# Attention phase: the non-edge mask moves from an identity matmul on the TensorEngine to a ScalarE write that seeds the score banks before accumulation

A Trainium2 kernel in raw Bass, reviewed for correctness before it was run.

## The reference

~~~python
import numpy as np
import jax
import jax.numpy as jnp
def _softmax(x, axis=-1):
    return jax.nn.softmax(x, axis=axis)
def _gelu(x):
    return jax.nn.gelu(x, approximate=True)
def _silu(x):
    return jax.nn.silu(x)
def _sigmoid(x):
    return jax.nn.sigmoid(x)
def _layernorm(x, axis=-1, eps=1e-5):
    m = jnp.mean(x, axis=axis, keepdims=True)
    v = jnp.var(x, axis=axis, keepdims=True)
    return (x - m) / jnp.sqrt(v + eps)
def _scatter_add(tgt, idx, src, axis=0):
    return tgt.at[idx].add(src)
def _segment_sum(src, seg, n):
    return jax.ops.segment_sum(src, seg, n)
kernel_name = 'mk_adj_resnorm_d2_adj_512_242202'
def setup_inputs(seed: int = 0):
    np.random.seed(seed)
    _w = jnp.asarray
    def _rec_inputs():
        import jax
        import jax.numpy as jnp
        _gk = jax.random.key(seed)
        x = -0.0005207 + 1.001 * jax.random.normal(jax.random.fold_in(_gk, 1), (4096, 512), jnp.float32)
        _w = (1.0 + jnp.arange(4096, dtype=jnp.float32)) ** -0.5
        _w = _w / _w.mean()
        _pij = jnp.clip(0.0078125 * _w[:, None] * _w[None, :], 0.0, 1.0)
        _a = jax.random.uniform(jax.random.fold_in(_gk, 2), (4096, 4096)) < _pij
        _af = _a.astype(jnp.float32)
        adj = _af
        return x, adj
    x, adj = _rec_inputs()
    def _L0_gnn_setup():
        import jax, jax.numpy as jnp
        import numpy as np
        NHEADS = 8
        OUT_FEATURES = 64
        ALPHA = 0.2
        NEG_INF = -10000000000.0
        key = jax.random.key(seed)
        k1, k2, k3, k4, k5 = jax.random.split(key, 5)
        n, in_f = (4096, 512)
        x = jax.random.normal(k1, (n, in_f), dtype=jnp.float32)
        adj = (jax.random.uniform(k2, (n, n)) < 0.01).astype(jnp.float32)
        weight = jax.random.normal(k3, (in_f, NHEADS * OUT_FEATURES), dtype=jnp.float32) * (1.0 / np.sqrt(in_f))
        linear_i = jax.random.normal(k4, (1, NHEADS, OUT_FEATURES), dtype=jnp.float32) * 0.1
        linear_j = jax.random.normal(k5, (1, NHEADS, OUT_FEATURES), dtype=jnp.float32) * 0.1
        return {'x': x, 'adj': adj, 'weight': weight, 'linear_i': linear_i, 'linear_j': linear_j}
    _L0_gnn_all = _L0_gnn_setup()
    _L0_gnn_in = {k: v for k, v in _L0_gnn_all.items() if k in ('weight', 'linear_i', 'linear_j', )}
    del _L0_gnn_all
    def _L1_gnn_setup():
        import jax, jax.numpy as jnp
        import numpy as np
        N = 4096
        INPUT_DIM = 512
        KEY_DIM = 64
        OUT_DIM = 512
        N_HEADS = 8
        IDENTITY_BIAS = 0.01
        MASK_VAL = 1e+16
        def _xavier(key, shape, gain=np.sqrt(2.0)):
            std = gain * np.sqrt(2.0 / (shape[-2] + shape[-1]))
            return jax.random.normal(key, shape, dtype=jnp.float32) * np.float32(std)
        key = jax.random.key(seed)
        kx, ka, kk, kq, kv, ko = jax.random.split(key, 6)
        node_matrix = jax.random.normal(kx, (N, INPUT_DIM), dtype=jnp.float32)
        adjacency_matrix = jax.random.bernoulli(ka, 0.01, (N, N)).astype(jnp.float32)
        Wks = _xavier(kk, (N_HEADS, INPUT_DIM, KEY_DIM))
        Wqs = _xavier(kq, (N_HEADS, INPUT_DIM, KEY_DIM))
        Wvs = _xavier(kv, (N_HEADS, INPUT_DIM, KEY_DIM))
        Wo = _xavier(ko, (N_HEADS, KEY_DIM, OUT_DIM))
        return {'node_matrix': node_matrix, 'adjacency_matrix': adjacency_matrix, 'Wks': Wks, 'Wqs': Wqs, 'Wvs': Wvs, 'Wo': Wo}
    _L1_gnn_all = _L1_gnn_setup()
    _L1_gnn_in = {k: v for k, v in _L1_gnn_all.items() if k in ('Wks', 'Wqs', 'Wvs', 'Wo', )}
    del _L1_gnn_all
    return {
        "x": x,
        "adj": adj,
        "L0_gnn_weight": _L0_gnn_in["weight"],
        "L0_gnn_linear_i": _L0_gnn_in["linear_i"],
        "L0_gnn_linear_j": _L0_gnn_in["linear_j"],
        "L1_gnn_Wks": _L1_gnn_in["Wks"],
        "L1_gnn_Wqs": _L1_gnn_in["Wqs"],
        "L1_gnn_Wvs": _L1_gnn_in["Wvs"],
        "L1_gnn_Wo": _L1_gnn_in["Wo"],
    }
def reference(x, adj, L0_gnn_weight, L0_gnn_linear_i, L0_gnn_linear_j, L1_gnn_Wks, L1_gnn_Wqs, L1_gnn_Wvs, L1_gnn_Wo):
    import jax
    import jax.numpy as jnp
    def _L0_gnn_ref(x, adj, weight, linear_i, linear_j):
        import jax, jax.numpy as jnp
        import numpy as np
        NHEADS = 8
        OUT_FEATURES = 64
        ALPHA = 0.2
        NEG_INF = -10000000000.0
        n = x.shape[0]
        wh = (x @ weight).reshape(n, NHEADS, OUT_FEATURES)
        awh_i = (wh * linear_i).sum(axis=2)
        awh_j = (wh * linear_j).sum(axis=2)
        e = jax.nn.leaky_relu(awh_i[:, None, :] + awh_j[None, :, :], negative_slope=ALPHA)
        e = e + ((1.0 - adj) * NEG_INF)[:, :, None]
        a = jax.nn.softmax(e, axis=1)
        out = jnp.einsum('ijh,jhf->ihf', a, wh)
        return out.reshape(n, NHEADS * OUT_FEATURES)
    def _L1_gnn_ref(node_matrix, adjacency_matrix, Wks, Wqs, Wvs, Wo):
        import jax, jax.numpy as jnp
        import numpy as np
        N = 4096
        INPUT_DIM = 512
        KEY_DIM = 64
        OUT_DIM = 512
        N_HEADS = 8
        IDENTITY_BIAS = 0.01
        MASK_VAL = 1e+16
        def _xavier(key, shape, gain=np.sqrt(2.0)):
            std = gain * np.sqrt(2.0 / (shape[-2] + shape[-1]))
            return jax.random.normal(key, shape, dtype=jnp.float32) * np.float32(std)
        n = node_matrix.shape[0]
        kd = Wks.shape[-1]
        eye = jnp.eye(n, dtype=node_matrix.dtype)
        adj = jnp.maximum(adjacency_matrix, eye)
        q = jnp.einsum('nd,hdk->hnk', node_matrix, Wqs)
        k = jnp.einsum('nd,hdk->hnk', node_matrix, Wks)
        v = jnp.einsum('nd,hdk->hnk', node_matrix, Wvs)
        scores = jnp.einsum('hqk,hmk->hqm', q, k) * kd ** (-0.5)
        scores = scores + IDENTITY_BIAS * eye - MASK_VAL * (1.0 - adj)
        att = jax.nn.softmax(scores, axis=-1)
        return jnp.einsum('hqm,hmk,hko->qo', att, v, Wo)
    x = _layernorm(x + _L0_gnn_ref(x, adj, L0_gnn_weight, L0_gnn_linear_i, L0_gnn_linear_j), axis=-1)
    x = _layernorm(x + _L1_gnn_ref(x, adj, L1_gnn_Wks, L1_gnn_Wqs, L1_gnn_Wvs, L1_gnn_Wo), axis=-1)
    return x
_drawn_inputs = setup_inputs
def setup_inputs(seed=0):
    import zlib
    import numpy as np
    out = dict(_drawn_inputs(seed))
    spreads = {}
    factors = {}
    for name, (base, spread) in spreads.items():
        noise = np.random.default_rng([zlib.crc32(name.encode()), seed]).standard_normal(out[name].shape)
        drawn = base * np.exp(spread * noise) if base else spread * noise
        out[name] = jnp.asarray(drawn.astype(out[name].dtype))
    for name, factor in factors.items():
        out[name] = (out[name] * factor).astype(out[name].dtype)
    return out
~~~

## The kernel before

This version passed the check below.

Parts that the change does not touch are left out, as marked.

~~~python
import math
from contextlib import ExitStack
import numpy as np
import concourse.bass as bass
from concourse import mybir
F32 = mybir.dt.float32
BF16 = mybir.dt.bfloat16
I32 = mybir.dt.int32
U16 = mybir.dt.uint16
F16 = mybir.dt.float16
ALU = mybir.AluOpType
ACT = mybir.ActivationFunctionType
X = mybir.AxisListType.X
ds = bass.ds
P = 128
N = 4096
D = 512
H = 8
F = D // H
KB = D // P
NT = N // P
CW = 512
C = N // CW
TC = CW // P
U = C * H
PIECES = N // CW
VG = 2 * F + 2
VA = 2 * F + 1
BIG = 2.0 ** 56
STEEP = 2.0 ** 60
VSCALE = 4096.0
PSHIFT = 8.0 * 25 * math.log(2.0)
HALVE = 2.0 ** -5
UPPER = 2.0 ** 16
SLOPE = 0.2
EPS = 1e-5
IDENTITY_BIAS = 0.01
# ... lines 38 to 48 left out
class Space:
    def __init__(self, nc, ctx, tag):
        self.nc, self.ctx, self.tag = nc, ctx, tag
    def sb(self, name, shape, dt):
        return self.ctx.enter_context(self.nc.sbuf_tensor(f"{self.tag}_{name}", shape, dt))
    def ps(self, name, shape, dt):
        return self.ctx.enter_context(self.nc.psum_tensor(f"{self.tag}_{name}", shape, dt))
    def sem(self, name):
        return self.ctx.enter_context(self.nc.semaphore(f"{self.tag}_{name}"))
def make_constants(nc, k):
    with ExitStack() as ctx:
        s = Space(nc, ctx, "c")
        made = s.sem("made")
        block = ctx.enter_context(nc.Block())
        @block.gpsimd
        def _(pool):
            nc.gpsimd.memset(k.identf[:], 0.0).then_inc(made, 1)
            pool.wait_ge(made, 1)
            nc.gpsimd.affine_select(out=k.identf[:], in_=k.identf[:], compare_op=ALU.not_equal, fill=1.0, base=0,
                                    pattern=[[-1, P]], channel_multiplier=1).then_inc(made, 1)
            nc.gpsimd.memset(k.negblk[:], -1.0).then_inc(made, 1)
            pool.wait_ge(made, 3)
            nc.gpsimd.affine_select(out=k.negblk[:], in_=k.negblk[:], compare_op=ALU.is_ge, fill=0.0, base=0,
                                    pattern=[[1, CW]], channel_multiplier=-P).then_inc(made, 1)
            pool.wait_ge(made, 4)
            nc.gpsimd.affine_select(out=k.negblk[:], in_=k.negblk[:], compare_op=ALU.is_ge, fill=0.0, base=P - 1,
                                    pattern=[[-1, CW]], channel_multiplier=P).then_inc(made, 1)
            pool.wait_ge(made, 5)
        @block.vector
        def _(dve):
            dve.wait_ge(made, 2)
            hi = float(np.float16(8 * IDENTITY_BIAS))
            nc.vector.tensor_copy(k.identb[:], k.identf[:])
            nc.vector.tensor_copy(k.identh[:], k.identf[:])
            nc.vector.tensor_scalar(k.negbig[:], k.identf[:], -BIG / 2, None, ALU.mult)
            nc.vector.tensor_scalar(k.bias_hi[:], k.identf[:], hi, None, ALU.mult)
            nc.vector.tensor_scalar(k.bias_lo[:], k.identf[:], 8 * IDENTITY_BIAS - hi, None, ALU.mult)
            nc.vector.tensor_scalar(k.offdiag[:], k.identf[:], -1.0, 1.0, ALU.mult, ALU.add)
            nc.vector.memset(k.ones[:], 1.0)
def project_gat(nc, k, x, weight, linear_i, linear_j, scr):
    with ExitStack() as ctx:
        s = Space(nc, ctx, "a")
        w = s.sb("w", [P, KB, D], F32)
        lin = s.sb("lin", [P, 2, D], F32)
        wl = s.sb("wl", [P, D], F32)
        w2 = s.sb("w2", [P, KB, 2 * H], F32)
        xs = s.sb("xs", [P, 2, TC, D], F32)
        xT = s.sb("xT", [P, 2, KB, CW], F32)
        wh = s.sb("wh", [P, NT, D], F32)
        aij = s.sb("aij", [P, NT, 2 * H], F32)
        aT = s.sb("aT", [2 * H, N], F32)
        top = s.sb("top", [P, 1], F32)
        topT = s.sb("topT", [2 * H, 1], F32)
        turned = s.ps("turned", [P, 2, D], F32)
        ps_wh = s.ps("ps_wh", [P, 2, D], F32)
        ps_a = s.ps("ps_a", [P, 2, 512], F32)
# ... lines 105 to 131 left out
        def _(pe):
            def chunk(i, b):
                c = 2 * i + b
                pe.wait_ge(loaded_x[b], 16 * (i + 1))
                for t in range(TC):
                    pe.wait_ge(t_copied, TC * c + t + 1)
                    for kb in range(KB):
                        mm = pe.transpose(turned[:, t % 2, kb * P:(kb + 1) * P], xs[:, b, t, kb * P:(kb + 1) * P], k.identf[:])
                    mm.then_inc(t_done, 1)
                pe.wait_ge(t_copied, TC * (c + 1) + 2)
                for t in range(TC):
# ... lines 143 to 145 left out
                    for kb in range(KB):
                        mm = pe.matmul(ps_a[:, t % 2, 0:2 * H], xT[:, b, kb, t * P:(t + 1) * P], w2[:, kb, :],
                                       start=kb == 0, stop=kb == KB - 1)
                    mm.then_inc(wh_done, 1)
                pe.wait_ge(aT_copied, c + 1)
                for kb in range(KB):
                    mm = pe.matmul(ps_aT[:, 0, :], w2[:, kb, :], xT[:, b, kb, :], start=kb == 0, stop=kb == KB - 1)
                mm.then_inc(aT_done, 1)
            pe.wait_ge(loaded_w, 48)
            pe.wait_ge(folded, 1)
# ... lines 156 to 159 left out
            for t in range(NT):
                mm = pe.matmul(ps_wh[:, 0, :], k.ones[:], wh[:, t, :], start=t == 0, stop=t == NT - 1)
            mm.then_inc(sum_done, 1)
        @block.vector
        def _(dve):
# ... lines 165 to 182 left out
            nc.vector.tensor_reduce(top[:], wh[:].rearrange("p t d -> p (t d)"), X, ALU.max,
                                    apply_absolute_value=True).then_inc(topped, 1)
            dve.wait_ge(aT_copied, C + 1)
            nc.vector.tensor_reduce(topT[:], aT[:], X, ALU.max).then_inc(topped, 1)
            dve.wait_ge(sum_done, 1)
            nc.vector.tensor_scalar(k.mean_wh[:], ps_wh[:, 0, :], 1.0 / N, None, ALU.mult)
            dve.wait_ge(wh_copied, 2 * NT + 3)
            nc.vector.tensor_copy(k.a_i[:], aij[:, :, 0:H])
# ... lines 191 to 204 left out
def build_tables(nc, k, adj, scr):
    with ExitStack() as ctx:
# ... lines 207 to 235 left out
        G = C * C
# ... lines 237 to 291 left out
        def _(dve):
# ... lines 293 to 306 left out
            link(nc.vector.tensor_tensor(t2[:], t2[:], k.row_factors[:, :, :, 0], ALU.subtract))
            nc.vector.tensor_scalar(steep[:], k.a_j[:].rearrange("p t h -> p h t"), STEEP, None, ALU.mult).then_inc(ready, 1)
            dve.wait_ge(exped, 4)
            link(nc.vector.tensor_scalar(vf[:], vf[:], VSCALE, None, ALU.mult))
            odd = vf[:, 1].rearrange("p (a t) h -> p a t h", t=4)[:, :, 2:4, :]
# ... lines 312 to 316 left out
            with dve.Fori(0, NT // 2) as i:
                for b in range(4):
# ... lines 319 to 322 left out
                    dve.wait_ge(row_out[b % 2], 16 * (2 * i + b // 2 + 1))
                    nc.vector.tensor_scalar(rowm[:, b % 2], stage[:, b], BIG, -BIG, ALU.mult, ALU.add).then_inc(masked, 1)
                for b in range(2):
                    t = 2 * i + b
# ... lines 327 to 337 left out
        def _(act):
# ... lines 339 to 342 left out
            act.wait_ge(chain, 4)
            nc.scalar.activation(vf[:, 0], shift[:], ACT.Exp).then_inc(exped, 1)
            nc.scalar.activation(vf[:, 1], shift[:], ACT.Exp, scale=SLOPE).then_inc(exped, 1)
            act.wait_ge(chain, 9)
            nc.scalar.activation(k.row_factors[:, :, :, 0], t1[:], ACT.Exp).then_inc(exped, 1)
            nc.scalar.activation(k.row_factors[:, :, :, 1], t2[:], ACT.Exp).then_inc(exped, 1)
            act.wait_ge(ready, 2)
            with act.Fori(0, NT // 2) as i:
# ... lines 351 to 364 left out
        def _(pe):
            pe.sem_inc(copied, 2)
            with pe.Fori(0, G // 4) as i:
                for b in range(4):
# ... lines 369 to 371 left out
                    for jt in range(TC):
                        for it in range(TC):
                            mm = pe.transpose(turned[:, b % 2, jt, it * P:(it + 1) * P],
                                              none[:, b % 2, it, jt * P:(jt + 1) * P], k.identb[:])
                    mm.then_inc(t_done, 1)
def gat(nc, k, x, scr):
    PAIRS = NT // 2
    RING = 8
    with ExitStack() as ctx:
# ... lines 381 to 414 left out
        def _(sp):
# ... lines 416 to 421 left out
            def load_piece(at, g):
                sp.dma_start(strip[:, g * TC:(g + 1) * TC, :], strip_v[:, g, :, ds(at, CW)]).then_inc(strip_in[g], 16)
            def chunk(c, last):
                after = (c + 1) * CW if isinstance(c, int) else sp.snap((c + 1) * CW)
# ... lines 426 to 470 left out
        def _(dve):
            link = Chain(dve, chain)
            EVAC = 3
# ... lines 474 to 485 left out
            def end_chunk(c):
                link(nc.vector.tensor_scalar(lone[:], den[:], 0.0, None, ALU.is_equal))
                link(nc.vector.tensor_tensor(den[:], den[:], lone[:], ALU.add))
                link(nc.vector.reciprocal(den[:], den[:]))
                nc.vector.tensor_scalar(rden[:], den[:], k.top_wh[:, 0:1], None, ALU.mult).then_inc(den_ready, 1)
            def norm_chunk(c):
                dve.wait_ge(y_ready, c + 1)
# ... lines 493 to 500 left out
            def chunk(c, first):
                n = H * EVAC + 3 + 2
                link.at((c - 1) * n + (H - 1) * EVAC if not first else 0)
                for h in range(H):
                    for j in range(PAIRS):
                        p = PAIRS * (c * H + h) + j
                        if h == 0 and j % 2 == 0:
                            dve.wait_ge(strip_in[j // 2], 16 * (c + 1))
                        dve.wait_ge(stepped, p + 1)
                        if j % 2 == 0:
# ... lines 511 to 533 left out
        def _(pe):
            pe.sem_inc(multiplied, RING)
            def unit(u, i, b):
                for j in range(PAIRS):
# ... lines 538 to 540 left out
                    for t in range(2):
                        for it in range(TC):
# ... lines 543 to 547 left out
                            for edges, lo, hi in products:
                                mm = pe.matmul(acc[:, b, it, lo:hi], edges, vals[:, b, 2 * j + t, lo:hi],
                                               start=j == 0 and t == 0 and lo == 0, stop=j == PAIRS - 1 and t == 1,
                                               skip_group_check=True)
                    mm.then_inc(multiplied, 1)
            unit(0, 0, 0)
            unit(1, 0, 1)
# ... lines 555 to 558 left out
        @block.gpsimd
        def _(pool):
            def chunk(c, first):
                pool.wait_ge(den_ready, c + 1)
                if not first:
                    pool.wait_ge(y_normed, c)
                    pool.wait_ge(y_out, 16 * c)
                nc.gpsimd.tensor_tensor(y[:].rearrange("p t (h f) -> p (t h) f", f=F), num[:].rearrange("p t h f -> p (t h) f"),
                                        rden[:].rearrange("p t h -> p (t h)").unsqueeze(2).to_broadcast([P, TC * H, F]),
                                        ALU.mult).then_inc(pchain, 1)
                for t in range(TC):
                    nc.gpsimd.tensor_tensor(y2[:, t, :].rearrange("p (h f) -> p h f", f=F),
                                            lone[:, t, :].unsqueeze(2).to_broadcast([P, H, F]),
                                            k.mean_wh[:].rearrange("p (h f) -> p h f", f=F), ALU.mult).then_inc(pchain, 1)
                pool.wait_ge(pchain, (TC + 2) * c + TC + 1)
                pool.sem_inc(summed, 1)
                nc.gpsimd.tensor_tensor(y[:], y[:], y2[:], ALU.add).then_inc(pchain, 1)
                pool.wait_ge(pchain, (TC + 2) * (c + 1))
                pool.wait_ge(x_in, 16 * (c + 1))
                nc.gpsimd.tensor_tensor(y2[:], y[:], xs[:], ALU.add).then_inc(y_ready, 1)
                pool.wait_ge(y_ready, c + 1)
                pool.sem_inc(x_used, 1)
                pool.dma_start(y_v[:, ds(c * TC, TC), :], y2[:]).then_inc(y_out, 16)
            chunk(0, True)
            with pool.Fori(1, C) as c:
                chunk(c, False)
            pool.wait_ge(y_out, 16 * C)
def project_heads(nc, k, Wks, Wqs, Wvs, scr):
    with ExitStack() as ctx:
# ... lines 588 to 612 left out
        GROUPS = 2 * KB + TC
# ... lines 614 to 654 left out
        def _(dve):
            link = Chain(dve, chain)
            link(nc.vector.tensor_scalar(tmp[:], k.stats[:, :, 1], EPS, None, ALU.add))
            dve.wait_ge(rooted, 1)
            link(nc.vector.reciprocal(rstd[:], root[:]))
# ... lines 660 to 689 left out
        def _(pe):
# ... lines 691 to 694 left out
            with pe.Fori(0, C // 2) as i:
                for b in range(2):
                    c = 2 * i + b
                    for t in range(TC):
                        pe.wait_ge(normed, TC * c + t + 1)
                        pe.wait_ge(t_copied, TC * c + t + 1)
                        for kb in range(KB):
                            mm = pe.transpose(turned[:, t % 2, kb * P:(kb + 1) * P], x1[:, b, t, kb * P:(kb + 1) * P], k.identf[:])
                        mm.then_inc(t_done, 1)
                    pe.wait_ge(t_copied, TC * (c + 1) + 2)
                    for g in range(GROUPS):
                        pe.wait_ge(low, GROUPS * c + g + 1)
                        for kb in range(KB):
                            if g < 2 * KB:
                                w, fb = (wq, wk)[g // KB], g % KB
                                mm = pe.matmul(ps[:, g % 4, :], w[:, kb, 2 * fb:2 * fb + 2, :].rearrange("p h f -> p (h f)"), xT[:, kb, :],
                                               start=kb == 0, stop=kb == KB - 1)
                            else:
                                t = g - 2 * KB
                                mm = pe.matmul(ps[:, g % 4, :], xT[:, kb, t * P:(t + 1) * P], wv[:, kb].rearrange("p h f -> p (h f)"),
                                               start=kb == 0, stop=kb == KB - 1)
                        mm.then_inc(done, 1)
        @block.scalar
        def _(act):
# ... lines 719 to 725 left out
            with act.Fori(0, C // 2) as i:
                for b in range(2):
                    c = 2 * i + b
                    for g in range(GROUPS):
                        act.wait_ge(done, GROUPS * c + g + 2)
                        if g < KB:
                            act.wait_ge(out[g % 4], 96 * c + 64)
                            nc.scalar.copy(hi[:, g % 4, :], ps[:, g % 4, :]).then_inc(high, 1)
                        elif g < 2 * KB:
                            act.wait_ge(out[g % 4], 96 * c + 64 + 32)
                            nc.scalar.copy(hi[:, g % 4, :], ps[:, g % 4, :]).then_inc(high, 1)
# ... lines 737 to 741 left out
def attend(nc, k, scr):
    WIDE = 2 * CW
    STEPS, ERING, SLOTS, TILES, LAG = NT // 2, 4, 3, TC * N // WIDE, 3
    ROWS_B = F + TC
    VW = VA + F + 1
    share = [2] + [1] * 6 + [2] + [1] * 6 + [0, 0]
    assert sum(share) == TILES and len(share) == STEPS
    with ExitStack() as ctx:
        s = Space(nc, ctx, "m")
        kA = s.sb("kA", [P, SLOTS, N], F16)
        kB = s.sb("kB", [P, SLOTS, N], F16)
        qA = s.sb("qA", [P, SLOTS, CW], F16)
        qB = s.sb("qB", [P, SLOTS, CW], F16)
        v = s.sb("v", [P, SLOTS, NT, VA], F16)
        strip = s.sb("strip", [P, NT, CW], BF16)
        rows = s.sb("rows", [P, TC, N], BF16)
        junk = s.sb("junk", [P, 2, WIDE], BF16)
        most = s.sb("most", [P, TC, N // WIDE], F32)
        cmax = s.sb("cmax", [P, TC], F32)
        whole = s.sb("whole", [P, 2, WIDE], I32)
        halves = s.sb("halves", [P, ERING, WIDE, 2], F16)
        got = s.sb("got", [P, 2, 2 * VW], F32)
        num = s.sb("num", [P, TC, F], F32)
        den = s.sb("den", [P, TC, 1], F32)
        rden = s.sb("rden", [P, TC, 1], F32)
        o = s.sb("o", [P, TC, F], F32)
        scores = s.ps("scores", [P, 2, 2 * CW], F32)
        rough = s.ps("rough", [P, 2, CW], F32)
        acc = s.ps("acc", [P, 2, CW], F32)
        unit_in = [s.sem(f"unit_in{b}") for b in range(SLOTS)]
        strip_in = [s.sem(f"strip_in{g}") for g in range(PIECES)]
        rows_in = [s.sem(f"rows_in{g}") for g in range(PIECES)]
        ones_in, strip_fixed, rows_fixed = s.sem("ones_in"), s.sem("strip_fixed"), s.sem("rows_fixed")
        rough_done, max_taken, max_ready, max_turned = s.sem("rough_done"), s.sem("max_taken"), s.sem("max_ready"), s.sem("max_turned")
        scored, exped, split, multiplied = s.sem("scored"), s.sem("exped"), s.sem("split"), s.sem("multiplied")
        copied, got_used, chain, o_ready = s.sem("copied"), s.sem("got_used"), s.sem("chain"), s.sem("o_ready")
        o_out, passed, passed_p, passed_v = (s.sem(n) for n in ("o_out", "passed", "passed_p", "passed_v"))
        block = ctx.enter_context(nc.Block())
        strip_v = scr.no_edge_T.rearrange("(g t p) i -> p g t i", p=P, g=PIECES)
        rows_v = scr.row_mask.rearrange("(n p) m -> p n m", p=P)
        o_v = scr.o.rearrange("(n p) d -> p n d", p=P)
        TAKEN = TILES + 1
        @block.sync
        def _(sp):
            def place(u):
                c, h = (u >> 3) & (C - 1), u & (H - 1)
                where = (c * CW, h * F, c * TC, h)
                return where if isinstance(u, int) else tuple(sp.snap(w) for w in where)
            def load_unit(where, b):
                at, hf, tile, h = where
                for half in range(2):
                    sp.dma_start(kA[half * F:(half + 1) * F, b, :], scr.k_hi[ds(hf, F), ds(at, N)]).then_inc(unit_in[b], 16)
                sp.dma_start(qA[0:F, b, :], scr.q_hi[ds(hf, F), ds(at, CW)]).then_inc(unit_in[b], 16)
                sp.dma_start(qA[F:P, b, :], scr.q_lo[ds(hf, F), ds(at, CW)]).then_inc(unit_in[b], 16)
                sp.dma_start(qB[0:F, b, :], scr.q_hi[ds(hf, F), ds(at, CW)]).then_inc(unit_in[b], 16)
                sp.dma_start(kB[0:F, b, :], scr.k_lo[ds(hf, F), ds(at, N)]).then_inc(unit_in[b], 16)
# ... lines 798 to 800 left out
            for u in range(U - SLOTS):
                sp.wait_ge(multiplied, STEPS * (u + 1))
                load_unit(place(u + SLOTS), u % SLOTS)
        @block.gpsimd
        def _(pool):
            def rows_piece(c, g):
                at = ((c + g) & (C - 1)) * CW if not isinstance(c, int) else (c + g) % C * CW
                pool.dma_start(rows[:, :, g * CW:(g + 1) * CW], rows_v[:, ds(c * TC, TC), ds(at, CW)]).then_inc(rows_in[g], 16)
            def strip_piece(c, g):
                piece = (c + g) & (C - 1) if not isinstance(c, int) else (c + g) % C
                pool.dma_start(strip[:, g * TC:(g + 1) * TC, :],
                               strip_v[:, ds(piece, 1), :, ds(c * CW, CW)].rearrange("p a t i -> p (a t) i")).then_inc(strip_in[g], 16)
            def fix(mask, arrived, done, c):
                pool.wait_ge(arrived, 16 * (c + 1))
                for t in range(TC):
                    ins = nc.gpsimd.tensor_tensor(mask[:, t, t * P:(t + 1) * P], mask[:, t, t * P:(t + 1) * P], k.offdiag[:], ALU.mult)
                    ins.then_inc(done, 1)
            nc.gpsimd.memset(kB[F:P, :, :], 1.0).then_inc(ones_in, 1)
            pool.wait_ge(ones_in, 1)
            for g in range(PIECES):
                rows_piece(0, g)
                strip_piece(0, g)
            fix(rows, rows_in[0], rows_fixed, 0)
            fix(strip, strip_in[0], strip_fixed, 0)
            for c in range(1, C):
                for g in range(PIECES):
                    pool.wait_ge(max_taken, TAKEN * (H * c - 1) + TC * (g * CW // WIDE + 1))
                    gate(pool, passed_p)
                    rows_piece(c, g)
                    if g == 0:
                        fix(rows, rows_in[0], rows_fixed, c)
                for g in range(PIECES):
                    pool.wait_ge(scored, STEPS * (H * c - 1) + 2 * (g + 1))
                    gate(pool, passed_p)
                    strip_piece(c, g)
                    if g == 0:
                        fix(strip, strip_in[0], strip_fixed, c)
        def unit_chunk(u):
            return u // H if isinstance(u, int) else (u >> 3) & (C - 1)
        @block.tensor
        def _(pe):
            def max_tile(u, b, n):
                if n >= 1:
                    pe.wait_ge(max_taken, TAKEN * u + n)
                for half in range(2):
                    at = n // TC * WIDE + half * CW
                    mm = pe.matmul(rough[:, half, :], qA[:, b, n % TC * P:(n % TC + 1) * P], kA[:, b, at:at + CW], start=True, stop=True)
                mm.then_inc(rough_done, 1)
            def turn_max(u):
                pe.wait_ge(max_ready, u + 1)
                pe.transpose(rough[0:TC, 0, 0:P], cmax[:], k.identf[:]).then_inc(max_turned, 1)
            def products(u, b, st):
                pe.wait_ge(split, STEPS * u + st + 1)
                if st == 0 and not (isinstance(u, int) and u == 0):
                    pe.wait_ge(copied, u)
                for t in range(2):
                    for q in range(TC):
                        for half, at, skip in ((1, 0, 0), (0, VA, F)):
                            mm = pe.matmul(acc[:, q // 2, q % 2 * VW + at:q % 2 * VW + at + VA - skip],
                                           halves[:, st % ERING, t * CW + q * P:t * CW + (q + 1) * P, half],
                                           v[:, b, 2 * st + t, skip:VA], start=st == 0 and t == 0 and q % 2 == 0 and half == 1,
                                           stop=st == STEPS - 1 and t == 1, skip_group_check=True)
                mm.then_inc(multiplied, 1)
            def score(u, b, st):
                if not (isinstance(u, int) and u == 0 and st < 2):
                    pe.wait_ge(exped, STEPS * u + st - 1)
                if st == 0:
                    pe.wait_ge(max_taken, TAKEN * (u + 1))
                    pe.wait_ge(strip_fixed, TC * (unit_chunk(u) + 1))
                elif st % 2 == 0:
                    pe.wait_ge(strip_in[st // 2], 16 * (unit_chunk(u) + 1))
                for t in range(2):
                    m = 2 * st + t
                    to = scores[:, st % 2, t * CW:(t + 1) * CW]
                    pe.matmul(to, kA[:, b, m * P:(m + 1) * P], qA[:, b, :], start=True, stop=False, skip_group_check=True)
                    if m < TC:
                        for part in (k.bias_hi, k.bias_lo):
                            pe.matmul(to[:, m * P:(m + 1) * P], part[:], k.identh[:], start=False, stop=False, skip_group_check=True)
                    pe.matmul(to, k.negbig[:], strip[:, m, :], start=False, stop=False, skip_group_check=True)
                    mm = pe.matmul(to, kB[0:ROWS_B, b, m * P:(m + 1) * P], qB[0:ROWS_B, b, :], start=False, stop=True, skip_group_check=True)
                mm.then_inc(scored, 1)
            def unit(u, b, first=False, last=False, i=0):
                n = 0
                if not last:
                    pe.wait_ge(unit_in[(b + 1) % SLOTS], 16 * 7 * (i + (b + 1) // SLOTS + 1))
                for st in range(STEPS):
                    score(u, b, st)
                    if not last and share[st]:
                        max_tile(u + 1, (b + 1) % SLOTS, n)
                        n += 1
                    if st >= LAG:
                        products(u, b, st - LAG)
                    elif not first:
                        products(u - 1, (b - 1) % SLOTS, STEPS - LAG + st)
                    if not last and share[st] == 2:
                        max_tile(u + 1, (b + 1) % SLOTS, n)
                        n += 1
                    if st == STEPS - 2 and not last:
                        turn_max(u + 1)
            pe.wait_ge(unit_in[0], 16 * 7)
            pe.wait_ge(ones_in, 1)
            for n in range(TILES):
                max_tile(0, 0, n)
            turn_max(0)
            unit(0, 0, first=True)
            for u in range(1, U):
                unit(u, u % SLOTS, last=u == U - 1, i=u // SLOTS)
            for st in range(STEPS - LAG, STEPS):
                products(U - 1, (U - 1) % SLOTS, st)
        @block.scalar
        def _(act):
            def copy_out(u):
                act.wait_ge(multiplied, STEPS * (u + 1))
                act.wait_ge(got_used, u + 1)
                nc.scalar.copy(got[:], acc[:, :, 0:2 * VW]).then_inc(copied, 1)
            def store(u):
                act.wait_ge(o_ready, u + 1)
                c, h = (u // H, u % H) if isinstance(u, int) else ((u >> 3) & (C - 1), u & (H - 1))
                act.dma_start(o_v[:, ds(c * TC, TC), ds(h * F, F)], o[:]).then_inc(o_out, 16)
            def unit(u, first):
                for st in range(STEPS):
                    if st == 10 and not first:
                        store(u - 1)
                    act.wait_ge(scored, STEPS * u + st + 1)
                    if not (first and st < 2):
                        act.wait_ge(split, STEPS * u + st - 1)
                    nc.scalar.activation(whole[:, st % 2], scores[:, st % 2], ACT.Exp, scale=0.125).then_inc(exped, 1)
                    if st == 2 and not first:
                        copy_out(u - 1)
            act.sem_inc(got_used, 1)
            act.sem_inc(o_out, 16)
            unit(0, True)
            for u in range(1, U):
                unit(u, False)
            copy_out(U - 1)
            store(U - 1)
            act.wait_ge(o_out, 16 * (U + 1))
        @block.vector
        def _(dve):
            link = Chain(dve, chain)
            def tile_there(u, n):
                if n == 0:
                    dve.wait_ge(rows_fixed, TC * (unit_chunk(u) + 1))
                elif n % TC == 0:
                    dve.wait_ge(rows_in[n // TC * 2], 16 * (unit_chunk(u) + 1))
                if n % TC == 0:
                    dve.wait_ge(rows_in[n // TC * 2 + 1], 16 * (unit_chunk(u) + 1))
                dve.wait_ge(rough_done, TILES * u + n + 1)
            def take_max(n):
                nc.vector.tensor_tensor_reduce(out=junk[:, n % 2], in0=rough[:].rearrange("p a m -> p (a m)"),
                                               in1=rows[:, n % TC, n // TC * WIDE:(n // TC + 1) * WIDE],
                                               scale=1.0, scalar=-3.0e38, op0=ALU.add, op1=ALU.max,
                                               accum_out=most[:, n % TC, n // TC:n // TC + 1]).then_inc(max_taken, 1)
            def reduce_max(u):
# ... lines 955 to 962 left out
            def evacuate(u):
# ... lines 964 to 971 left out
                nc.vector.tensor_tensor(o[:], num[:], rden[:].to_broadcast([P, TC, F]), ALU.mult).then_inc(o_ready, 1)
            def split_up(u, st, first=False):
                dve.wait_ge(exped, STEPS * u + st + 1)
                if not (first and st < ERING):
                    dve.wait_ge(multiplied, STEPS * u + st - ERING + 1)
                nc.vector.tensor_scalar(halves[:, st % ERING].rearrange("p n z -> p (n z)"), whole[:, st % 2].bitcast(U16),
                                        HALVE, None, ALU.mult).then_inc(split, 1)
            def unit(u, b, first=False, last=False):
                if not first:
                    link.at(3 * (u - 1))
                n = 0
                for st in range(STEPS):
                    if st == STEPS - 1 and not last:
                        place_max(u + 1, (b + 1) % SLOTS)
                    if st > 0:
                        split_up(u, st - 1, first)
                    elif not first:
                        split_up(u - 1, STEPS - 1)
                    if st == 5 and not first:
                        evacuate(u - 1)
                    if not last:
                        for m in range(share[st]):
                            tile_there(u + 1, n)
                            gate(dve, passed_v)
                            take_max(n)
                            n += 1
                        if n == TILES and share[st]:
                            reduce_max(u + 1)
            for n in range(TILES):
# ... lines 1001 to 1003 left out
            place_max(0, 0)
            unit(0, 0, first=True)
            for u in range(1, U):
                unit(u, u % SLOTS, last=u == U - 1)
            split_up(U - 1, STEPS - 1)
            link.at(3 * (U - 1))
            evacuate(U - 1)
def finish(nc, k, Wo, scr, out):
    with ExitStack() as ctx:
# ... lines 1013 to 1057 left out
        def _(pe):
            pe.sem_inc(t_copied, 2)
            pe.wait_ge(w_in, 16)
            def tile(i, b, t, first=False):
                n = TC * (2 * i + b) + t
                pe.wait_ge(t_copied, n + 1)
                for kb in range(KB):
                    mm = pe.transpose(turned[:, t % 2, kb * P:(kb + 1) * P], os_[:, b, t, kb * P:(kb + 1) * P], k.identf[:])
                mm.then_inc(t_done, 1)
                pe.wait_ge(t_copied, n + 1 + 2)
                if not (first and b == 0 and t < 2):
                    pe.wait_ge(y_added, n - 1)
                for kb in range(KB):
                    mm = pe.matmul(ps_y[:, t % 2, :], oT[:, t % 2, kb, :], wo[:, kb, :], start=kb == 0, stop=kb == KB - 1)
                mm.then_inc(y_done, 1)
            def pair(i, first):
                for b in range(2):
                    pe.wait_ge(c_in[b], 32 * (i + 1))
                    for t in range(TC):
                        tile(i, b, t, first)
            pair(0, True)
            with pe.Fori(1, C // 2) as i:
                pair(i, False)
        @block.vector
        def _(dve):
            link = Chain(dve, chain)
            LINKS = 7
            dve.sem_inc(z_out[0], 16)
            dve.sem_inc(z_out[1], 16)
            with dve.Fori(0, C // 2) as i:
                for b in range(2):
# ... lines 1089 to 1101 left out
                    link(ins)
                    nc.vector.tensor_scalar(tmp[:], mv[:, :, 1], EPS, None, ALU.add).then_inc(var_ready, 1)
                    dve.wait_ge(rooted, c + 1)
                    link(nc.vector.reciprocal(rstd[:], root[:]))
# ... lines 1106 to 1120 left out
                act.wait_ge(var_ready, c + 1)
                nc.scalar.activation(root[:], tmp[:], ACT.Sqrt).then_inc(rooted, 1)
            for t in range(TC):
                turn(0, t)
            with act.Fori(1, C) as c:
                turn(c, 0)
                take_root(c - 1)
                for t in range(1, TC):
                    turn(c, t)
            take_root(C - 1)
class Kept:
    pass
def build(nc, x, adj, weight, linear_i, linear_j, Wks, Wqs, Wvs, Wo, out):
    k, scr = Kept(), Kept()
    with ExitStack() as ctx:
        s = Space(nc, ctx, "k")
        def dram(name, shape, dt):
            return nc.dram_tensor(f"scr_{name}", shape, dt, kind="Internal").ap()
        k.identf = s.sb("identf", [P, P], F32)
        k.identb = s.sb("identb", [P, P], BF16)
        k.identh = s.sb("identh", [P, P], F16)
        k.negbig = s.sb("negbig", [P, P], BF16)
        k.bias_hi = s.sb("bias_hi", [P, P], F16)
        k.bias_lo = s.sb("bias_lo", [P, P], F16)
        k.offdiag = s.sb("offdiag", [P, P], BF16)
        k.ones = s.sb("ones", [P, P], F32)
        k.negblk = s.sb("negblk", [TC, CW], F32)
        k.mean_wh = s.sb("mean_wh", [P, D], F32)
        k.a_i = s.sb("a_i", [P, NT, H], F32)
        k.a_j = s.sb("a_j", [P, NT, H], F32)
        k.row_factors = s.sb("row_factors", [P, NT, H, 2], F32)
        k.top_wh = s.sb("top_wh", [P, 1], F32)
        k.stats = s.sb("stats", [P, NT, 2], F32)
        scr.a_i = dram("a_i", (H, N), F32)
        scr.top_a = dram("top_a", (2 * H, 1), F32)
        scr.top_wh = dram("top_wh", (P, 1), F32)
        scr.wh = dram("wh", (P, NT, D), F32)
        scr.steep = dram("steep", (H, P, NT), F32)
        scr.gat_v = dram("gat_v", (H, P, NT, 2 * VG), F16)
        scr.row_mask = dram("row_mask", (N, N), BF16)
        scr.no_edge_T = dram("no_edge_T", (N, N), BF16)
        scr.y = dram("y", (N, D), F32)
        scr.x1 = dram("x1", (N, D), F32)
# ... lines 1164 to 1176 left out
_INS = ["x", "adj", "L0_gnn_weight", "L0_gnn_linear_i", "L0_gnn_linear_j", "L1_gnn_Wks", "L1_gnn_Wqs", "L1_gnn_Wvs", "L1_gnn_Wo"]
def kernel(**inputs):
    import concourse.bacc as _bacc
    from concourse.bass_utils import run_bass_kernel_spmd as _run
    nc = _bacc.Bacc("TRN2", target_bir_lowering=False, num_devices=1)
    arrays, args = {}, []
    for name in _INS:
        a = np.ascontiguousarray(inputs[name])
        arrays[f"in_{name}"] = a
        args.append(nc.dram_tensor(f"in_{name}", a.shape, mybir.dt.from_np(a.dtype), kind="ExternalInput").ap())
    args.append(nc.dram_tensor("out_0", (N, D), F32, kind="ExternalOutput").ap())
# ... lines 1188 to 1190 left out
~~~

## The change

Each score step used to spend two matmuls multiplying `k.negbig` by the mask strip. Now ScalarE writes `strip * -BIG/2` into the score banks two steps ahead, and the score matmuls accumulate onto it with `start=False`. Four opening matmuls set the written-bits of all four banks once, so that every later matmul adds to the seed. The semaphore `seeded` replaces PE's waits on `exped` and the strip, and it also tells Pool when a strip piece may be reloaded; `negbig` is dropped.

~~~diff
--- before.py
+++ after.py
@@ -79,9 +79,8 @@
             dve.wait_ge(made, 2)
             hi = float(np.float16(8 * IDENTITY_BIAS))
             nc.vector.tensor_copy(k.identb[:], k.identf[:])
             nc.vector.tensor_copy(k.identh[:], k.identf[:])
-            nc.vector.tensor_scalar(k.negbig[:], k.identf[:], -BIG / 2, None, ALU.mult)
             nc.vector.tensor_scalar(k.bias_hi[:], k.identf[:], hi, None, ALU.mult)
             nc.vector.tensor_scalar(k.bias_lo[:], k.identf[:], 8 * IDENTITY_BIAS - hi, None, ALU.mult)
             nc.vector.tensor_scalar(k.offdiag[:], k.identf[:], -1.0, 1.0, ALU.mult, ALU.add)
             nc.vector.memset(k.ones[:], 1.0)
@@ -772,8 +771,9 @@
         strip_in = [s.sem(f"strip_in{g}") for g in range(PIECES)]
         rows_in = [s.sem(f"rows_in{g}") for g in range(PIECES)]
         ones_in, strip_fixed, rows_fixed = s.sem("ones_in"), s.sem("strip_fixed"), s.sem("rows_fixed")
         rough_done, max_taken, max_ready, max_turned = s.sem("rough_done"), s.sem("max_taken"), s.sem("max_ready"), s.sem("max_turned")
+        opened, seeded = s.sem("opened"), s.sem("seeded")
         scored, exped, split, multiplied = s.sem("scored"), s.sem("exped"), s.sem("split"), s.sem("multiplied")
         copied, got_used, chain, o_ready = s.sem("copied"), s.sem("got_used"), s.sem("chain"), s.sem("o_ready")
         o_out, passed, passed_p, passed_v = (s.sem(n) for n in ("o_out", "passed", "passed_p", "passed_v"))
         block = ctx.enter_context(nc.Block())
@@ -829,9 +829,9 @@
                     rows_piece(c, g)
                     if g == 0:
                         fix(rows, rows_in[0], rows_fixed, c)
                 for g in range(PIECES):
-                    pool.wait_ge(scored, STEPS * (H * c - 1) + 2 * (g + 1))
+                    pool.wait_ge(seeded, STEPS * (H * c - 1) + 2 * (g + 1))
                     gate(pool, passed_p)
                     strip_piece(c, g)
                     if g == 0:
                         fix(strip, strip_in[0], strip_fixed, c)
@@ -861,23 +861,18 @@
                                            v[:, b, 2 * st + t, skip:VA], start=st == 0 and t == 0 and q % 2 == 0 and half == 1,
                                            stop=st == STEPS - 1 and t == 1, skip_group_check=True)
                 mm.then_inc(multiplied, 1)
             def score(u, b, st):
-                if not (isinstance(u, int) and u == 0 and st < 2):
-                    pe.wait_ge(exped, STEPS * u + st - 1)
                 if st == 0:
                     pe.wait_ge(max_taken, TAKEN * (u + 1))
-                    pe.wait_ge(strip_fixed, TC * (unit_chunk(u) + 1))
-                elif st % 2 == 0:
-                    pe.wait_ge(strip_in[st // 2], 16 * (unit_chunk(u) + 1))
+                pe.wait_ge(seeded, STEPS * u + st + 1)
                 for t in range(2):
                     m = 2 * st + t
                     to = scores[:, st % 2, t * CW:(t + 1) * CW]
-                    pe.matmul(to, kA[:, b, m * P:(m + 1) * P], qA[:, b, :], start=True, stop=False, skip_group_check=True)
+                    pe.matmul(to, kA[:, b, m * P:(m + 1) * P], qA[:, b, :], start=False, stop=False, skip_group_check=True)
                     if m < TC:
                         for part in (k.bias_hi, k.bias_lo):
                             pe.matmul(to[:, m * P:(m + 1) * P], part[:], k.identh[:], start=False, stop=False, skip_group_check=True)
-                    pe.matmul(to, k.negbig[:], strip[:, m, :], start=False, stop=False, skip_group_check=True)
                     mm = pe.matmul(to, kB[0:ROWS_B, b, m * P:(m + 1) * P], qB[0:ROWS_B, b, :], start=False, stop=True, skip_group_check=True)
                 mm.then_inc(scored, 1)
             def unit(u, b, first=False, last=False, i=0):
                 n = 0
@@ -898,8 +893,11 @@
                     if st == STEPS - 2 and not last:
                         turn_max(u + 1)
             pe.wait_ge(unit_in[0], 16 * 7)
             pe.wait_ge(ones_in, 1)
+            for bank in range(4):
+                mm = pe.matmul(scores[:, bank // 2, bank % 2 * CW:(bank % 2 + 1) * CW], kA[:, 0, 0:P], kA[:, 0, 0:CW], start=True, stop=True)
+            mm.then_inc(opened, 1)
             for n in range(TILES):
                 max_tile(0, 0, n)
             turn_max(0)
             unit(0, 0, first=True)
@@ -916,20 +914,33 @@
             def store(u):
                 act.wait_ge(o_ready, u + 1)
                 c, h = (u // H, u % H) if isinstance(u, int) else ((u >> 3) & (C - 1), u & (H - 1))
                 act.dma_start(o_v[:, ds(c * TC, TC), ds(h * F, F)], o[:]).then_inc(o_out, 16)
+            def seed(n):
+                u, st = n // STEPS, n % STEPS
+                if st == 0:
+                    act.wait_ge(strip_fixed, TC * (unit_chunk(u) + 1))
+                elif st % 2 == 0:
+                    act.wait_ge(strip_in[st // 2], 16 * (unit_chunk(u) + 1))
+                nc.scalar.activation(scores[:, n % 2], strip[:, 2 * st:2 * st + 2, :].rearrange("p t i -> p (t i)"), ACT.Copy,
+                                     scale=-BIG / 2).then_inc(seeded, 1)
             def unit(u, first):
                 for st in range(STEPS):
                     if st == 10 and not first:
                         store(u - 1)
                     act.wait_ge(scored, STEPS * u + st + 1)
                     if not (first and st < 2):
                         act.wait_ge(split, STEPS * u + st - 1)
                     nc.scalar.activation(whole[:, st % 2], scores[:, st % 2], ACT.Exp, scale=0.125).then_inc(exped, 1)
+                    if STEPS * u + st + 2 < U * STEPS:
+                        seed(STEPS * u + st + 2)
                     if st == 2 and not first:
                         copy_out(u - 1)
             act.sem_inc(got_used, 1)
             act.sem_inc(o_out, 16)
+            act.wait_ge(opened, 1)
+            seed(0)
+            seed(1)
             unit(0, True)
             for u in range(1, U):
                 unit(u, False)
             copy_out(U - 1)
@@ -1138,9 +1149,8 @@
             return nc.dram_tensor(f"scr_{name}", shape, dt, kind="Internal").ap()
         k.identf = s.sb("identf", [P, P], F32)
         k.identb = s.sb("identb", [P, P], BF16)
         k.identh = s.sb("identh", [P, P], F16)
-        k.negbig = s.sb("negbig", [P, P], BF16)
         k.bias_hi = s.sb("bias_hi", [P, P], F16)
         k.bias_lo = s.sb("bias_lo", [P, P], F16)
         k.offdiag = s.sb("offdiag", [P, P], BF16)
         k.ones = s.sb("ones", [P, P], F32)
~~~

## The check

The check is the build for the chip, then a run in the instruction-level simulator with its race detector on. The run must end, and the outputs must be finite and agree with the reference within bounds. The ways it can end:

A. it passes
B. a data race: two accesses to the same memory (SBUF, PSUM or DRAM) that nothing orders, a PSUM bank conflict among them
C. a semaphore race: a wait that different increments can meet, or an increment or clear that is not ordered with a wait and can change what the wait sees
D. deadlock or hang: instructions wait on each other for ever, whether the build finds the cycle, the simulator stops, or the run times out
E. NaN or inf turns up in an output or on the way
F. wrong values: finite, but they differ from the reference by more than the check allows
G. a read of memory that was never written or still holds another tile's data, or an access out of bounds
H. the build refuses the kernel: no space, an operand or instruction that the hardware rules do not allow, or a check of the builder such as low-precision accumulation
I. the chip stops the program with an error

## The review, before the run

**Written-bits of the score banks (highest risk).** `scores` is `[P, 2, 2*CW]` F32, four whole banks. A matmul without `start` adds only where the bit is set, and the Trainium skill's PSUM page says ScalarE writes neither set nor clear it.
- The opening loop writes `scores[:, bank // 2, bank % 2 * CW:(bank % 2 + 1) * CW]` for banks 0 to 3, with M = 128 and N = 512 and `start=True`. Every bit is therefore set.
- Its operands come from `kA` slot 0, after `pe.wait_ge(unit_in[0], 16 * 7)`.
- No later matmul into `scores` has `start=True`. `rough` and `acc` occupy the other four banks, so their starts cannot clear these bits.
- Every `start=False` score matmul carries `skip_group_check=True`.

**Who touches a score bank, for step n.**
- Opening matmuls to seeds 0 and 1: `act.wait_ge(opened, 1)`. The increment sits on the last of four in-order matmuls.
- Seed n to score n: `pe.wait_ge(seeded, STEPS * u + st + 1)`, which is n+1 increments.
- Score n to exp n: `act.wait_ge(scored, STEPS * u + st + 1)`, unchanged.
- Exp n to seed n+2: consecutive on ScalarE, read then write of the same bank. No semaphore stands between them, only queue order. This place deserves the least trust. ScalarE is a strict FIFO and the hazard is write-after-read, so the earlier read leads the later write. It is not the read-after-write case that `Chain` guards on VectorE.
- PE lost its wait on `exped`, but `seeded` at n+1 follows exp n-2 in ScalarE order, so the old protection survives.
- While ScalarE seeds one bank pair, PE can only be in the other pair, because score n waits for seed n. No bank collision follows.

**Strip buffer.** Apart from Pool's fix, only ScalarE reads it now.
- At st 0 the seed waits `strip_fixed >= TC*(chunk+1)`. Pool's fix covers tiles 0 to 3, exactly st 0 and 1.
- At even st it waits `strip_in[st // 2]`. Piece g covers st 2g and 2g+1, so the odd step is covered too.
- Reload waits `seeded >= STEPS*(H*c-1) + 2*(g+1)`. The seed of unit Hc-1, st 2g+1 is increment 16(Hc-1)+2g+2, the same number, so the last reader has finished.
- The next chunk's increments to `strip_in` and `strip_fixed` come after ScalarE's last wait on the old value, so no wait is ambiguous.

**Counts.** Seeds 0 and 1 come first, then one per exp under `STEPS * u + st + 2 < U * STEPS`. That gives 1024 seeds for 1024 scores. STEPS is even, so `n % 2` agrees with `st % 2`.

**Deadlock.**
- Seed n needs exp n-2, which needs score n-2 and an earlier split.
- At a chunk change, seed (Hc, 0) follows exp (Hc-1, 14). Pool could reload and fix piece 0 once seeds 0 and 1 of unit Hc-1 were done.
- Pool's rows loop waits on maxima taken during unit Hc-2, before the strip loop needs to move.
- At st 2 ScalarE issues seed (u, 4) before `copy_out(u - 1)`. PE reaches `products(u-1, 15)` with only seeds up to (u, 2), so no cycle forms.

**Operands.** Input is `[P, 1024]` BF16 contiguous, output `[P, 1024]` F32 across two banks; exp already reads that span in one instruction. Copy uses an immediate scale of -2^55, exact in fp32.

**Numerics.** The old product with a diagonal of -2^55 equals `strip * -2^55` exactly. On edges the seed is signed zero. On non-edges the score is absorbed, and exp gives 0 as before. Diagonal zeroing is kept.

**Removed `negbig`.** No visible use remains; an omitted one would break the build, which looks unlikely.

**Remaining doubt.** A detector strict about same-engine write-after-read, or a simulator that treats engine writes under accumulation differently.

Chances: A 0.79, B 0.07, C 0.02, D 0.02, E 0.01, F 0.05, G 0.01, H 0.03, I 0.00.

Forecast: A

## The result

The version failed with a data race.

~~~text
RaceCondition: Single-core race (core 0)
WRITE(m_scores) without proper synchronization with prior op READ(m_scores) which is Activation instruction #2473, but this WRITE is only synchronized with Activation instructions through #2471.
Prior Instruction I-32919 : ACT Activation wait:S[m_scored]>=1 out=[dt.int32@m_whole_set:[[2048, 128], [1, 1024]]] in=[dt.float32@m_scores_set:[[2048, 128], [1, 1024]], 0, 0.125, 0] func=ActivationFunctionType.Exp  update:S[m_exped]++1
Current Instruction I-32921 : ACT Activation wait:S[m_strip_in1]>=16 out=[dt.float32@m_scores_set:[[2048, 128], [1, 1024]]] in=[dt.bfloat16@m_strip_set+2048:[[16384, 128], [1, 1024]], 0, -36028797018963970, 0] func=ActivationFunctionType.Copy  update:S[m_seeded]++1
~~~

## The repair

A later version passed the same check. Against the failing version:

~~~diff
--- before.py
+++ after.py
@@ -915,18 +915,20 @@
                 act.wait_ge(o_ready, u + 1)
                 c, h = (u // H, u % H) if isinstance(u, int) else ((u >> 3) & (C - 1), u & (H - 1))
                 act.dma_start(o_v[:, ds(c * TC, TC), ds(h * F, F)], o[:]).then_inc(o_out, 16)
             def seed(n):
                 u, st = n // STEPS, n % STEPS
                 if st == 0:
                     act.wait_ge(strip_fixed, TC * (unit_chunk(u) + 1))
                 elif st % 2 == 0:
                     act.wait_ge(strip_in[st // 2], 16 * (unit_chunk(u) + 1))
+                if n >= 2:
+                    act.wait_ge(exped, n - 1)
                 nc.scalar.activation(scores[:, n % 2], strip[:, 2 * st:2 * st + 2, :].rearrange("p t i -> p (t i)"), ACT.Copy,
                                      scale=-BIG / 2).then_inc(seeded, 1)
             def unit(u, first):
                 for st in range(STEPS):
                     if st == 10 and not first:
                         store(u - 1)
                     act.wait_ge(scored, STEPS * u + st + 1)
                     if not (first and st < 2):
                         act.wait_ge(split, STEPS * u + st - 1)
~~~

## Why

**The lines.** ScalarE now both reads and writes the score banks. In `unit`, each trip issues `nc.scalar.activation(whole[:, st % 2], scores[:, st % 2], ACT.Exp, scale=0.125).then_inc(exped, 1)` and then, in all but the last two trips of the run, calls `seed(STEPS * u + st + 2)`. That seed writes `scores[:, n % 2]` with n two higher, so it writes the very banks that exp has just read. The only waits inside `seed` are on `strip_fixed` and `strip_in`. Nothing there waits for the exp to complete.

**How the message arises.** The prior instruction waits for `S[m_scored]>=1` and reads `m_scores_set` at no offset. That is exp 0: u = 0, st = 0, wait value 0 + 0 + 1. The current instruction is a Copy that waits for `S[m_strip_in1]>=16` and reads the strip at element 2048. Strip tiles are 512 wide, so 2048 is tile 4, which is `2 * st` for st = 2. It is `seed(2)`, the call made right after exp 0, and it writes `scores[:, 0]`.

The tool says the write is synchronised only through Activation instruction #2471, while the read is #2473. Before exp 0 the engine issued `seed(0)` and `seed(1)`. If these three are numbered consecutively, they are #2471, #2472 and #2473. The limit then fits: ScalarE has waited for `scored` to reach 1, PE raised that after `seeded` reached 1, and this proves that `seed(0)` finished. It proves nothing of exp 0. The numbering is an inference.

**What was lost.** Before the change the first writer of a reused bank was PE, and `pe.wait_ge(exped, STEPS * u + st - 1)` made it wait for exp n-2. The change made ScalarE the first writer and deleted that wait without putting one in front of the seed. PE's matmuls now rely on `seeded`.

**The repair.** The two lines `if n >= 2:` and `act.wait_ge(exped, n - 1)` are the whole difference. Exps 0 to n-2 make n-1 increments, so the wait is met when exp n-2 has completed. For `seed(2)` it asks for 1, which is exp 0. Seeds 0 and 1 have no earlier exp to follow, and `opened` orders them after the opening matmuls.

In the code shown, `exped` is raised only by ScalarE's exps, and those that the wait counts are ahead of the waiting seed in program order, so the wait adds no cycle. `seeded` at n+1 implies exp n-2 for PE.

This is a real ordering by a completion semaphore, so it cures the fault as the checker defines it. The written-bits, the opening matmuls, the strip waits and the removal of `negbig` are unchanged in the passing version and have no part in the fault.

**Not settled.** The runs shown do not say whether the failing version's values would have been right, or what time the added wait costs.

## On a chip

Harm on a chip is not shown. The Trainium skill's "ScalarE: Activation LUTs" says back-to-back ACTIVATEs overlap by about 93 ns, so issue order alone does not mean that the exp has finished when the seed begins. The stale data measured in "VectorE: DVE Perf Modes" is a read after a write, whereas here a write follows a read through an in-order queue, a case for which nothing shown measures damage, so it may be that only the checker objects.

## The review in hindsight

The review found the exact pair of instructions and called it the place of least trust, then closed it with "ScalarE is a strict FIFO and the hazard is write-after-read, so the earlier read leads the later write." That took in-order issue for completion. For this pair the check asked for an order that a semaphore carries, and no line of code supplied one.

The diff itself gave the sign. It deletes `pe.wait_ge(exped, STEPS * u + st - 1)`, the wait that guarded reuse of the bank, and `seed` contains no wait on `exped`. The visible code also waits on its own engine's results elsewhere, as in `pool.wait_ge(pchain, (TC + 2) * (c + 1))`, after which `y2`, just read by the previous add, is overwritten (the same wait also covers the read of `y`, which that add wrote). Listing what ScalarE had waited for at `seed(2)` gives `opened`, `strip_fixed`, `strip_in[1]` and `scored` at 1, none of which covers exp 0.

The other checks, on written-bits, strip reuse and counts, agree with the later version that passed. The review gave B 0.07 and forecast A.

## What to carry to other kernels

When a buffer's first writer moves to another engine, carry over every wait that guarded its reuse, even if the new writer is also the last reader. Between two ScalarE instructions this race detector did not take program order as a synchronisation, here for a write after a read; look for a wait that implies the earlier instruction's completion. For each write, list the semaphore values its engine has already waited on and see whether they imply that the last reader has completed.
